# A change to a kernel

A Trainium2 kernel in Tile for eight cores. Each change is traced through the code before it is run; then its result is given, and at the end why.

## The inputs

From the reference program:

~~~python
kernel_name = 'mk_adaln_d2_jaxref_r8_ca90e5'
~~~

The reference program's inputs, by name, type and shape, before any split over the cores:

~~~text
L0_attn_hidden_states: bfloat16 [8, 256, 128]
L0_attn_Wq: bfloat16 [128, 128]
L0_attn_bq: bfloat16 [128]
L0_attn_Wv: bfloat16 [128, 128]
L0_attn_bv: bfloat16 [128]
L0_attn_anomaly_matrix: bfloat16 [128, 128]
L0_ffn_router_w: bfloat16 [128, 8]
L0_ffn_router_b: bfloat16 [8]
L0_ffn_sw1: bfloat16 [128, 256]
L0_ffn_sb1: bfloat16 [256]
L0_ffn_sw2: bfloat16 [256, 128]
L0_ffn_sb2: bfloat16 [128]
L0_ffn_rw1: bfloat16 [8, 128, 256]
L0_ffn_rb1: bfloat16 [8, 256]
L0_ffn_rw2: bfloat16 [8, 256, 128]
L0_ffn_rb2: bfloat16 [8, 128]
L0_c: bfloat16 [8, 128]
L0_wmod: bfloat16 [128, 768]
L1_attn_Wq: bfloat16 [128, 128]
L1_attn_bq: bfloat16 [128]
L1_attn_Wk: bfloat16 [128, 128]
L1_attn_bk: bfloat16 [128]
L1_attn_Wv: bfloat16 [128, 128]
L1_attn_bv: bfloat16 [128]
L1_attn_temperature: bfloat16 [16, 1, 1]
L1_ffn_gate_w: bfloat16 [8, 128]
L1_ffn_w_gate: bfloat16 [8, 128, 176]
L1_ffn_w_up: bfloat16 [8, 128, 176]
L1_ffn_w_down: bfloat16 [8, 176, 128]
L1_ffn_sw_gate: bfloat16 [128, 176]
L1_ffn_sw_up: bfloat16 [128, 176]
L1_ffn_sw_down: bfloat16 [176, 128]
L1_ffn_shared_gate_w: bfloat16 [1, 128]
L1_c: bfloat16 [8, 128]
L1_wmod: bfloat16 [128, 768]
~~~

## The kernel

This version passes the check below.

~~~python
import ml_dtypes
import numpy as np
import concourse.tile as tile
from concourse import mybir
F32 = mybir.dt.float32
F16 = mybir.dt.float16
BF16 = mybir.dt.bfloat16
AF = mybir.ActivationFunctionType
ALU = mybir.AluOpType
AX = mybir.AxisListType
CORES = ("core_a", "core_b", "hbm")
def input_shard_spec():
    return {
        "L0_attn_hidden_states": (CORES, None, None),
        "L0_c": (CORES, None),
        "L1_c": (CORES, None),
    }
def kernel(tc: tile.TileContext, ins: dict, outs: list) -> None:
    nc = tc.nc
    V, T, G, SP = nc.vector, nc.tensor, nc.gpsimd, nc.sync
    out = outs[0]
    cst = np.zeros((128, 132), np.float32)
    cst[:, :128] = np.eye(128)
    for j in range(4):
        cst[:, 128 + j] = ((np.arange(128) % 32) // 8 == j).astype(np.float32)
    cb = np.zeros((128, 256), np.float32)
    cb[:, :128] = np.eye(128)
    cb[:16, 128:256] = (np.arange(128)[None, :] // 8 == np.arange(16)[:, None]).astype(np.float32)
    cb_d = nc.inline_tensor(cb.astype(ml_dtypes.bfloat16), name="cb")
    s9 = np.repeat(np.eye(9), 128, axis=1)
    s9_d = nc.inline_tensor(s9.astype(ml_dtypes.bfloat16), name="s9")
    cst_d = nc.inline_tensor(cst, name="cst")
    with tc.sbuf_pool(name="sb", bufs=1) as sb, tc.sbuf_pool(name="wk", bufs=3) as wk, tc.psum_pool(
        name="ps", bufs=2
    ) as ps:
        def A(shape, dt=F32):
            return ps.tile(shape, dt, tag="a", name="a", bufs=4)
        def B(shape, dt=F32):
            return ps.tile(shape, dt, tag="b", name="b", bufs=3)
        class ActQueue:
            def __init__(self, eng):
                self.eng, self.cur, self.since = eng, None, []
            def table(self, name):
                ld = self.eng.preload_act_table_set(name)
                for p in self.since:
                    tc.add_manual_dep(
                        ld.ins,
                        p.name,
                        mybir.DependencyInfo(mybir.DependencyClass.NoSync, mybir.DependencyReason.DATA),
                        reason="table",
                    )
                self.cur, self.since = ld.ins, [ld.ins]
            def _do(self, f, *a, after=None, **k):
                with tc.issue_after(after.ins if after is not None else self.cur):
                    r = f(*a, **k)
                self.since.append(r.ins)
                return r
            def activation(self, *a, **k):
                return self._do(self.eng.activation, *a, **k)
            def copy(self, *a, **k):
                return self._do(self.eng.copy, *a, **k)
            def mul(self, *a, **k):
                return self._do(self.eng.mul, *a, **k)
        S = ActQueue(nc.scalar)
        S.table("natural_log_exp_and_others")
        def load(name, shape, src, eng=SP, dt=BF16):
            t = sb.tile(shape, dt, name=name)
            eng.dma_start(out=t[:], in_=src)
            return t
        def col(ap):
            return ap.rearrange("(p o) -> p o", o=1)
        def row(ap):
            return ap.rearrange("(o p) -> o p", o=1)
        x_sb = load("x_sb", [128, 2, 128], ins["L0_attn_hidden_states"][0].rearrange("(p j) d -> p j d", j=2))
        c0 = load("c0", [128, 1], ins["L0_c"][:, :].rearrange("o p -> p o"))
        wm0 = load("wm0", [128, 768], ins["L0_wmod"][:, :])
        cs = load("cs", [128, 132], cst_d[:, :], dt=F32)
        ident = cs[:, 0:128]
        am0 = load("am0", [128, 128], ins["L0_attn_anomaly_matrix"][:, :])
        wq0 = load("wq0", [128, 128], ins["L0_attn_Wq"][:, :])
        cbt = load("cbt", [128, 256], cb_d[:, :])
        identb = cbt[:, 0:128]
        c1 = load("c1", [128, 1], ins["L1_c"][:, :].rearrange("o p -> p o"))
        wv0 = load("wv0", [128, 128], ins["L0_attn_Wv"][:, :])
        w1 = sb.tile([128, 9, 256], BF16, name="w1")
        w2 = sb.tile([128, 9, 2, 128], BF16, name="w2")
        SP.dma_start(out=w1[:, 8, :], in_=ins["L0_ffn_sw1"][:, :])
        SP.dma_start(out=w1[:, 0:8, :], in_=ins["L0_ffn_rw1"][:, :, :].rearrange("e d h -> d e h"))
        SP.dma_start(out=w2[:, 8, :, :], in_=ins["L0_ffn_sw2"][:, :].rearrange("(p c) d -> p c d", c=2))
        SP.dma_start(out=w2[:, 0:8, :, :], in_=ins["L0_ffn_rw2"][:, :, :].rearrange("e (p c) d -> p e c d", c=2))
        wm1 = load("wm1", [128, 768], ins["L1_wmod"][:, :])
        wqkv = sb.tile([128, 384], BF16, name="wqkv")
        for i, n in enumerate(("k", "v", "q")):
            SP.dma_start(out=wqkv[:, i * 128 : (i + 1) * 128], in_=ins["L1_attn_W" + n][:, :])
        wg = sb.tile([128, 9, 176], BF16, name="wg")
        wu = sb.tile([128, 9, 176], BF16, name="wu")
        wd = sb.tile([88, 9, 2, 128], BF16, name="wd")
        SP.dma_start(out=wg[:, 0:8, :], in_=ins["L1_ffn_w_gate"][:, :, :].rearrange("e d h -> d e h"))
        SP.dma_start(out=wg[:, 8, :], in_=ins["L1_ffn_sw_gate"][:, :])
        SP.dma_start(out=wu[:, 0:8, :], in_=ins["L1_ffn_w_up"][:, :, :].rearrange("e d h -> d e h"))
        SP.dma_start(out=wu[:, 8, :], in_=ins["L1_ffn_sw_up"][:, :])
        SP.dma_start(out=wd[:, 0:8, :, :], in_=ins["L1_ffn_w_down"][:, :, :].rearrange("e (p c) d -> p e c d", c=2))
        SP.dma_start(out=wd[:, 8, :, :], in_=ins["L1_ffn_sw_down"][:, :].rearrange("(p c) d -> p c d", c=2))
        sel9 = load("sel9", [9, 9, 128], s9_d[:, :].rearrange("e (a b) -> e a b", a=9))
        bq0 = load("bq0", [128, 1], col(ins["L0_attn_bq"][:]), G)
        bv0 = load("bv0", [1, 128], row(ins["L0_attn_bv"][:]), G)
        rwr = load("rwr", [128, 8], ins["L0_ffn_router_w"][:, :], G)
        rbr = load("rbr", [1, 8], row(ins["L0_ffn_router_b"][:]), G)
        rows = sb.tile([9, 3, 128], BF16, name="rows")
        rb1 = rows[:, 0:2, :].rearrange("e a b -> e (a b)")
        G.dma_start(out=rb1[0:8, :], in_=ins["L0_ffn_rb1"][:, :])
        G.dma_start(out=rb1[8:9, :], in_=row(ins["L0_ffn_sb1"][:]))
        G.dma_start(out=rows[0:8, 2, :], in_=ins["L1_ffn_gate_w"][:, :])
        G.dma_start(out=rows[8:9, 2, :], in_=ins["L1_ffn_shared_gate_w"][:, :])
        b2 = sb.tile([9, 128], BF16, name="b2")
        G.dma_start(out=b2[0:8, :], in_=ins["L0_ffn_rb2"][:, :])
        G.dma_start(out=b2[8:9, :], in_=row(ins["L0_ffn_sb2"][:]))
        temp = load("temp", [16, 1], ins["L1_attn_temperature"][:, 0, :], G)
        brow = sb.tile([1, 384], BF16, name="brow")
        for i, n in enumerate(("k", "v", "q")):
            G.dma_start(out=brow[:, i * 128 : (i + 1) * 128], in_=row(ins["L1_attn_b" + n][:]))
        eps = sb.tile([128, 3], F32, name="eps")
        V.memset(eps[:, 2:3], 1e-9)
        V.memset(eps[:, 0:1], 1e-5)
        V.memset(eps[:, 1:2], 1e-18)
        onesb = sb.tile([128, 256], BF16, name="onesb")
        V.memset(onesb[:], 1.0)
        o01 = sb.tile([128, 2, 2], F32, name="o01")
        V.memset(o01[:, :, 0], 0.0)
        V.memset(o01[:, :, 1], 1.0)
        ones32 = sb.tile([128, 128], F32, name="ones32")
        V.memset(ones32[:], 1.0)
        wps = ps.tile([128, 256], F32, tag="w", name="w", bufs=1)
        def warm(n, after=None):
            def go():
                for _ in range(n):
                    T.matmul(wps[:], onesb[:, 0:128], onesb[:], start=True, stop=True)
            if after is None:
                go()
            else:
                with tc.issue_after(after.ins):
                    go()
        warm(15)
        def silu_col(c, nm, after=None):
            e = sb.tile([128, 1], F32, name="sl" + nm)
            S.activation(e[:], c[:], AF.Exp, scale=-1.0, after=after)
            V.tensor_scalar(e[:], e[:], 1.0, None, op0=ALU.add)
            V.reciprocal(e[:], e[:])
            V.tensor_tensor(e[:], e[:], c[:], op=ALU.mult)
            return e
        def hilo_col(e, nm):
            hc = sb.tile([128, 2], BF16, name="hc" + nm)
            V.tensor_copy(hc[:, 0:1], e[:])
            t = V.tensor_tensor(hc[:, 1:2], e[:], hc[:, 0:1], op=ALU.subtract)
            return hc, t
        def mod_cols(wm, hl, nm):
            mc = B([128, 2, 2])
            for i, k in enumerate((0, 1, 3, 4)):
                for t in range(2):
                    T.matmul(mc[:, i // 2, i % 2 : i % 2 + 1], wm[:, k * 128 : (k + 1) * 128], hl[:, t : t + 1], start=t == 0, stop=t == 1)
            m = sb.tile([128, 2, 2], F32, name="mc" + nm)
            V.tensor_tensor(m[:], mc[:], o01[:], op=ALU.add)
            return m
        def gate_rows(wm, hl):
            mb = B([128, 2, 128])
            for i, k in enumerate((2, 5)):
                for t in range(2):
                    T.matmul(mb[:, i, :], hl[:, t, :], wm[:, k * 128 : (k + 1) * 128], start=t == 0, stop=t == 1)
            return mb
        def ln_T(x, nm, table=None, split=True):
            st = wk.tile([128, 2, 6], F32, name="ln_st")
            mv = sb.tile([128, 2, 2], F32, name="mv" + nm)
            rs = sb.tile([128, 2], F32, name="rs" + nm)
            for j in range(2):
                V.bn_stats(st[:, j, :], x[:, j, :])
            for j in range(2):
                V.bn_aggr(mv[:, j, :], st[:, j, :])
            S.activation(rs[:], mv[:, :, 1], AF.Ln, bias=eps[:, 0:1])
            S.activation(rs[:], rs[:], AF.Exp, scale=-0.5)
            if table:
                S.table(table)
            xn = sb.tile([128, 2, 128], F32, name="xn" + nm)
            tp = [B([128, 128]) for _ in range(2)] if split else [B([128, 256])]
            for j in range(2):
                V.tensor_scalar(xn[:, j, :], x[:, j, :], mv[:, j, 0:1], rs[:, j : j + 1], op0=ALU.subtract, op1=ALU.mult)
                t = T.transpose(tp[j][:] if split else tp[0][:, j * 128 : (j + 1) * 128], xn[:, j, :], ident)
            warm(5, t)
            return tp if split else tp[0]
        isq = float(1.0 / np.sqrt(128.0))
        st0 = sb.tile([128, 2, 6], F32, name="st0")
        mv0 = sb.tile([128, 2, 2], F32, name="mva")
        rs0 = sb.tile([128, 2], F32, name="rsa")
        for j in range(2):
            V.bn_stats(st0[:, j, :], x_sb[:, j, :])
        sl0 = silu_col(c0, "0")
        for j in range(2):
            V.bn_aggr(mv0[:, j, :], st0[:, j, :])
        hc0, last_hc = hilo_col(sl0, "0")
        S.activation(rs0[:], mv0[:, :, 1], AF.Ln, bias=eps[:, 0:1])
        S.activation(rs0[:], rs0[:], AF.Exp, scale=-0.5)
        mc0 = mod_cols(wm0, hc0, "0")
        xn = sb.tile([128, 2, 128], F32, name="xna")
        tp = [B([128, 128]) for _ in range(2)]
        for j in range(2):
            with tc.issue_after(last_hc.ins):
                V.tensor_scalar(xn[:, j, :], x_sb[:, j, :], mv0[:, j, 0:1], rs0[:, j : j + 1], op0=ALU.subtract, op1=ALU.mult)
            T.transpose(tp[j][:], xn[:, j, :], ident)
        bps = A([128, 128])
        T.matmul(bps[:], am0[:], wq0[:], start=True, stop=True)
        hT = sb.tile([128, 256], F32, name="hT")
        sq = sb.tile([128, 256], F32, name="sq")
        for j in range(2):
            o, q = slice(j * 128, j * 128 + 128), slice(128 - j * 128, 256 - j * 128)
            last_h = V.tensor_scalar(hT[:, o], tp[j][:], mc0[:, 0, 1:2], mc0[:, 0, 0:1], op0=ALU.mult, op1=ALU.add)
            S.activation(sq[:, q], tp[1 - j][:], AF.Square, scale=mc0[:, 0, 1:2], bias=mc0[:, 0, 0:1])
        ssb = A([128, 256])
        for j in (1, 0):
            T.matmul(ssb[:, j * 128 : j * 128 + 128], ones32[:], sq[:, j * 128 : j * 128 + 128], start=True, stop=True)
        bhl = sb.tile([128, 2, 128], BF16, name="bhl")
        S.copy(bhl[:, 0, :], bps[:])
        last_b = V.tensor_tensor(bhl[:, 1, :], bps[:], bhl[:, 0, :], op=ALU.subtract)
        gps = A([128, 129])
        for t in range(2):
            T.matmul(gps[:, 0:128], wq0[:], bhl[:, t, :], start=t == 0, stop=t == 1)
        for t in range(2):
            tm = T.matmul(gps[:, 128:129], bhl[:, t, :], bq0[:], start=t == 0, stop=t == 1)
        warm(3, tm)
        nb = sb.tile([128, 256], F32, name="nb")
        S.activation(nb[:], ssb[:], AF.Ln, bias=eps[:, 1:2])
        S.activation(nb[:], nb[:], AF.Exp, scale=0.5)
        gsb = sb.tile([128, 129], F32, name="gsb")
        V.tensor_scalar(gsb[:], gps[:], isq, None, op0=ALU.mult)
        rb = sb.tile([128, 256], F32, name="rb")
        S.activation(rb[:], nb[:], AF.Ln, bias=eps[:, 2:3])
        last_rb = S.activation(rb[:], rb[:], AF.Exp, scale=-1.0)
        yps = A([128, 256])
        t = T.matmul(yps[:], gsb[:, 0:128], hT[:], start=True, stop=True)
        warm(12, t)
        hl0 = sb.tile([128, 2, 128], BF16, name="hl0")
        with tc.issue_after(last_b.ins):
            V.tensor_scalar(hl0[:, 0, :], ones32[:], sl0[:, 0:1], None, op0=ALU.mult)
            V.scalar_tensor_tensor(hl0[:, 1, :], ones32[:], sl0[:, 0:1], hl0[:, 0, :], op0=ALU.mult, op1=ALU.subtract)
        mb = gate_rows(wm0, hl0)
        ng = sb.tile([128, 256], F32, name="ng")
        V.tensor_scalar(ng[:], nb[:], 1e-9, gsb[:, 128:129], op0=ALU.add, op1=ALU.mult)
        yT = sb.tile([128, 256], F32, name="yT")
        V.tensor_tensor(yT[:], yps[:], ng[:], op=ALU.add)
        sT = sb.tile([128, 256], F32, name="sT")
        last_s = V.tensor_tensor(sT[:], hT[:], rb[:], op=ALU.mult)
        gt0 = sb.tile([128, 2, 128], F32, name="gt0")
        gg0 = sb.tile([128, 2, 128], F32, name="gg0")
        with tc.issue_after(last_s.ins):
            V.tensor_scalar(gt0[:], mb[:], 0.0, 0.5, op0=ALU.is_ge, op1=ALU.subtract)
        scp = [A([128, 256]) for _ in range(2)]
        for i in range(2):
            t = T.matmul(scp[i][:], yT[:, i * 128 : (i + 1) * 128], sT[:], start=True, stop=True)
        nrm = sb.tile([128, 2], F32, name="nrm")
        rbc = sb.tile([128, 2], F32, name="rbc")
        ssc = B([128, 2])
        for j in range(2):
            T.matmul(ssc[:, j : j + 1], sq[:, j * 128 : (j + 1) * 128], ones32[:, 0:1], start=True, stop=True)
        S.activation(nrm[:], ssc[:], AF.Ln, bias=eps[:, 1:2], after=last_rb)
        S.activation(nrm[:], nrm[:], AF.Exp, scale=0.5)
        S.activation(rbc[:], nrm[:], AF.Ln, bias=eps[:, 2:3])
        S.activation(rbc[:], rbc[:], AF.Exp, scale=-1.0)
        identh = sb.tile([128, 128], F16, name="identh")
        wvT = sb.tile([128, 128], F32, name="wvT")
        wvp = B([128, 128], BF16)
        T.transpose(wvp[:], wv0[:], identb)
        with tc.issue_after(last_b.ins):
            V.tensor_copy(identh[:], identb)
            V.tensor_copy(wvT[:], wvp[:])
        P0 = sb.tile([128, 2, 256], F16, name="P0")
        z0 = sb.tile([128, 2], F32, name="z0")
        m0 = sb.tile([128, 2], F32, name="m0")
        ptp = [A([128, 2, 128], F16) for _ in range(2)]
        PT = sb.tile([128, 2, 256], F16, name="PT")
        vps = B([128, 2, 128])
        v0 = sb.tile([128, 2, 128], F16, name="v0")
        for j in range(2):
            T.matmul(vps[:, j, :], sT[:, j * 128 : (j + 1) * 128], wvT[:], start=True, stop=False)
            t = T.matmul(vps[:, j, :], onesb[0:1, 0:128], bv0[:], start=False, stop=True)
        warm(1, t)
        last_m = last_s
        for i in range(2):
            with tc.issue_after(last_m.ins):
                V.tensor_reduce(out=m0[:, i : i + 1], in_=scp[i][:], op=ALU.max, axis=AX.X, negate=True)
            last_m = V.tensor_tensor(m0[:, i : i + 1], m0[:, i : i + 1], rbc[:, i : i + 1], op=ALU.mult)
            last_pc = S.activation(P0[:, i, :], scp[i][:], AF.Exp, bias=m0[:, i : i + 1], scale=rbc[:, i : i + 1], accum_out=z0[:, i : i + 1])
            for k in range(2):
                t = T.transpose(ptp[i][:, k, :], P0[:, i, k * 128 : (k + 1) * 128], identh[:])
        with tc.issue_after(last_m.ins):
            V.scalar_tensor_tensor(gg0[:], mb[:], 4.0, gt0[:], op0=ALU.mult, op1=ALU.mult)
            V.scalar_tensor_tensor(gg0[:], gg0[:], 0.5, gt0[:], op0=ALU.max, op1=ALU.mult)
            V.tensor_tensor(v0[:], vps[:], gg0[:, 0:1, :].to_broadcast([128, 2, 128]), op=ALU.mult)
        rz = sb.tile([128, 2], F32, name="rz")
        x1 = sb.tile([128, 2, 128], F32, name="x1")
        for i in range(2):
            V.reciprocal(rz[:, i : i + 1], z0[:, i : i + 1])
        for i in range(2):
            last_p = V.tensor_copy(PT[:, :, i * 128 : (i + 1) * 128], ptp[i][:])
            V.tensor_tensor(rz[:, i : i + 1], rz[:, i : i + 1], nrm[:, i : i + 1], op=ALU.mult)
            cps = B([128, 128])
            for k in range(2):
                last_ctx = t = T.matmul(cps[:], PT[:, k, i * 128 : (i + 1) * 128], v0[:, k, :], start=k == 0, stop=k == 1)
            last_x1 = V.scalar_tensor_tensor(x1[:, i, :], cps[:], rz[:, i : i + 1], x_sb[:, i, :], op0=ALU.mult, op1=ALU.add)
        warm(10, t)
        rtp = A([128, 3, 10], BF16)
        with tc.issue_after(last_ctx.ins):
            for c in range(2):
                T.transpose(rtp[:, c, 0:9], rb1[:, c::2], identb[0:9, 0:9])
            T.transpose(rtp[:, 2, 0:9], rows[:, 2, :], identb[0:9, 0:9])
        w2g = sb.tile([128, 18, 128], F16, name="w2g")
        b2g = sb.tile([9, 128], F32, name="b2g")
        for lo, hi in ((0, 4), (16, 18), (4, 10), (10, 16)):
            G.tensor_tensor(
                w2g[:, lo:hi, :],
                w2[:].rearrange("p e c d -> p (e c) d")[:, lo:hi, :],
                gg0[:, 1:2, :].to_broadcast([128, hi - lo, 128]),
                op=ALU.mult,
            )
            if lo == 16:
                G.tensor_tensor(b2g[:], b2[:], gg0[0:9, 1, :], op=ALU.mult)
        def route(l, nm, renorm):
            mx = sb.tile([128, 2, 8], F32, name="mx" + nm)
            for j in range(2):
                V.max(out=mx[:, j, :], in_=l[:, j, 0:8])
            l8 = l[:, :, 0:8]
            d = sb.tile([128, 2, 8], F32, name="d" + nm)
            V.tensor_tensor(d[:], l8, mx[:, :, 0:1].to_broadcast([128, 2, 8]), op=ALU.subtract)
            S.activation(d[:], d[:], AF.Tanh, scale=0.5)
            msk = sb.tile([128, 2, 8], F32, name="k" + nm)
            V.tensor_tensor(msk[:], l8, mx[:, :, 1:2].to_broadcast([128, 2, 8]), op=ALU.is_ge)
            den = sb.tile([128, 2, 8], F32, name="n" + nm)
            V.tensor_scalar(den[:], d[:], -1.0, 1.0, op0=ALU.mult, op1=ALU.add)
            V.reciprocal(den[:], den[:])
            e = sb.tile([128, 2, 8], F32, name="e" + nm)
            V.scalar_tensor_tensor(e[:], d[:], 1.0, den[:], op0=ALU.add, op1=ALU.mult)
            em = sb.tile([128, 2, 8], F32, name="em" + nm)
            V.tensor_tensor(em[:], e[:], msk[:], op=ALU.mult)
            z = sb.tile([128, 2, 1], F32, name="z" + nm)
            V.tensor_reduce(out=z[:, :, 0], in_=em[:] if renorm else e[:], op=ALU.add, axis=AX.X)
            V.reciprocal(z[:], z[:])
            w = sb.tile([128, 2, 9], F32, name="w" + nm)
            V.tensor_tensor(w[:, :, 0:8], em[:], z[:].to_broadcast([128, 2, 8]), op=ALU.mult)
            return w
        def mod_T(tp, m, nm):
            h16 = sb.tile([128, 256], F16, name="h16" + nm)
            for j in range(2):
                sl = slice(j * 128, (j + 1) * 128)
                if j == 0:
                    V.tensor_scalar(h16[:, sl], tp[j][:], m[:, 1:2], m[:, 0:1], op0=ALU.mult, op1=ALU.add)
                else:
                    S.activation(h16[:, sl], tp[j][:], AF.Identity, scale=m[:, 1:2], bias=m[:, 0:1])
            return h16
        def copy_T(tp, nm):
            x32 = sb.tile([128, 256], F32, name="x32" + nm)
            for j in range(2):
                t = V.tensor_copy(x32[:, j * 128 : (j + 1) * 128], tp[j][:])
            return x32, t
        def router_prep(m, rw, nm, after, brow_=None):
            k = rw.shape[-1]
            rm = sb.tile([128, k], F32, name="rm" + nm)
            rf = sb.tile([128, k], F32, name="rf" + nm)
            sbc = sb.tile([128, 128], F32, name="sbc" + nm)
            rb_ = sb.tile([128, 1, k], F32, name="rb" + nm)
            S.mul(sbc[:], ones32[:], m[:, 0:1], after=after)
            S.copy(rf[:], rw, after=after)
            S.mul(rm[:], rw, m[:, 1:2], after=after)
            bp = A([128, k])
            with tc.issue_after(last_ctx.ins):
                T.matmul(bp[:], sbc[:], rf[:], start=True, stop=brow_ is None)
                if brow_ is not None:
                    T.matmul(bp[:], onesb[0:1, 0:128], brow_, start=False, stop=True)
            return rm, rb_, bp
        rm0, rb0, bp0 = router_prep(mc0[:, 1, :], rwr[:], "0", last_pc, rbr[:])
        def router_logits(x32, rm, rb_, nm, nw):
            k = rm.shape[-1]
            lg = B([128, 2, k])
            for j in range(2):
                t = T.matmul(lg[:, j, :], x32[:, j * 128 : (j + 1) * 128], rm[:], start=True, stop=True)
            warm(nw, t)
            l = sb.tile([128, 2, k], F32, name="lr" + nm)
            V.tensor_tensor(l[:], lg[:], rb_[:].to_broadcast([128, 2, k]), op=ALU.add)
            return l
        def prep1(after):
            with tc.issue_after(after.ins):
                mc1 = mod_cols(wm1, hc1, "1")
            mb1 = gate_rows(wm1, hl1)
            tps = A([128, 1])
            bkp = A([128, 128])
            with tc.issue_after(last_ctx.ins):
                T.matmul(tps[:], cbt[0:16, 128:256], temp[:], start=True, stop=True)
                T.matmul(bkp[:], onesb[0:1, 0:128], brow[:, 0:128], start=True, stop=True)
            bkb = sb.tile([128, 128], F32, name="bkb")
            S.copy(bkb[:], bkp[:])
            tcol = sb.tile([128, 1], F32, name="tcol")
            S.copy(tcol[:], tps[:])
            tmk = sb.tile([128, 4], F32, name="tmk")
            with tc.issue_after(after.ins):
                V.tensor_tensor(tmk[:], cs[:, 128:132], tcol[:].to_broadcast([128, 4]), op=ALU.mult)
            return mc1, mb1, bkb, tmk
        tp = ln_T(x1, "b", "gelu_and_others")
        h16 = mod_T(tp, mc0[:, 1, :], "b")
        x32, last_c = copy_T(tp, "b")
        S.copy(rb0[:, 0, :], bp0[:])
        rcol = sb.tile([128, 2, 9], F32, name="rcol")
        S.copy(rcol[:], rtp[:, 0:2, 0:9])
        rcolb = sb.tile([128, 9], BF16, name="rcolb")
        S.copy(rcolb[:], rtp[:, 2, 0:9])
        with tc.issue_after(last_c.ins):
            sl1 = silu_col(c1, "1", last_rb)
            hc1, _ = hilo_col(sl1, "1")
        hf1 = sb.tile([128, 128], F32, name="hf1")
        hl1 = sb.tile([128, 2, 128], BF16, name="hl1")
        G.tensor_scalar(hf1[:], ones32[:], sl1[:, 0:1], None, op0=ALU.mult)
        G.tensor_copy(hl1[:, 0, :], hf1[:])
        G.tensor_tensor(hl1[:, 1, :], hf1[:], hl1[:, 0, :], op=ALU.subtract)
        mc1, mb1, bkb, tmk = prep1(last_c)
        x2 = sb.tile([128, 2, 128], F32, name="x2")
        wr0 = None
        for n, e in enumerate([0, 1, 2, 3, 8, 4, 5, 6, 7]):
            up = A([128, 2, 256])
            a1 = wk.tile([128, 2, 256], F16, name="a1", bufs=6)
            for c in range(2):
                T.matmul(up[:, c, :], w1[:, e, c::2], h16[:], start=True, stop=True)
            for c in range(2):
                last_g = S.activation(a1[:, c, :], up[:, c, :], AF.Gelu, bias=rcol[:, c, e : e + 1])
            if n == 0:
                r = sb.tile([128, 2, 128], F32, name="gr1")
                S.copy(r[:], mb1[:], after=last_g)
                t = sb.tile([128, 2, 128], F32, name="gt1")
                G.tensor_scalar(t[:], r[:], 0.0, 0.5, op0=ALU.is_ge, op1=ALU.subtract)
                b = sb.tile([128, 2, 128], F32, name="gb1")
                G.tensor_tensor(b[:], r[:], t[:], op=ALU.mult)
                G.tensor_scalar(b[:], b[:], 4.0, 0.5, op0=ALU.mult, op1=ALU.max)
                gg1 = sb.tile([128, 2, 128], F32, name="gg1")
                G.tensor_tensor(gg1[:], b[:], t[:], op=ALU.mult)
                dga = sb.tile([128, 128], F32, name="dga")
                G.tensor_tensor(dga[:], ident, gg1[:, 0, :], op=ALU.mult)
                wdg = sb.tile([88, 18, 128], F16, name="wdg")
                G.tensor_tensor(wdg[:], wd[:].rearrange("p e c d -> p (e c) d"), gg1[0:88, 1:2, :].to_broadcast([88, 18, 128]), op=ALU.mult)
                lr0 = router_logits(x32, rm0, rb0, "0", 0)
                wr0 = route(lr0, "r0", False)
                V.memset(wr0[:, :, 8], 1.0)
            if e == 8:
                wtp = B([9, 256])
                for j in range(2):
                    T.transpose(wtp[:, j * 128 : (j + 1) * 128], wr0[:, j, :], ident)
                wT = sb.tile([9, 256], F32, name="wT")
                V.tensor_copy(wT[:], wtp[:])
            dn = B([128, 2, 128])
            for j in range(2):
                for c in range(2):
                    t = T.matmul(dn[:, j, :], a1[:, c, j * 128 : (j + 1) * 128], w2g[:, 2 * e + c, :], start=c == 0, stop=c == 1 and e != 8)
                if e == 8:
                    T.matmul(dn[:, j, :], wT[:, j * 128 : (j + 1) * 128], b2g[:], start=False, stop=True)
            if e == 8:
                V.tensor_tensor(x2[:], dn[:], x2[:], op=ALU.add)
            else:
                xin = x1 if n == 0 else x2
                for j in range(2):
                    V.scalar_tensor_tensor(x2[:, j, :], dn[:, j, :], wr0[:, j, e : e + 1], xin[:, j, :], op0=ALU.mult, op1=ALU.add)
        rm1, rb1_, bp1 = router_prep(mc1[:, 1, :], rcolb[:], "1", last_g)
        S.copy(rb1_[:, 0, :], bp1[:])
        S.table("natural_log_exp_and_others")
        warm(10, t)
        tp = ln_T(x2, "c")
        h16 = mod_T(tp, mc1[:, 0, :], "c")
        v1 = sb.tile([128, 2, 128], F16, name="v1")
        k16 = sb.tile([128, 2, 128], F16, name="k16")
        km = sb.tile([128, 4, 2, 128], F16, name="km")
        for j in range(2):
            kp = B([128, 128])
            T.matmul(kp[:], h16[:, j * 128 : (j + 1) * 128], wqkv[:, 0:128], start=True, stop=True)
            V.tensor_tensor(k16[:, j, :], kp[:], bkb[:], op=ALU.add)
        for j in range(2):
            vp = B([128, 128])
            T.matmul(vp[:], h16[:, j * 128 : (j + 1) * 128], wqkv[:, 128:256], start=True, stop=False)
            T.matmul(vp[:], onesb[0:1, 0:128], brow[:, 128:256], start=False, stop=True)
            S.copy(v1[:, j, :], vp[:])
        qp = B([128, 256])
        T.matmul(qp[:], wqkv[:, 256:384], h16[:], start=True, stop=False)
        T.matmul(qp[:], brow[:, 256:384], onesb[0:1, :], start=False, stop=True)
        for m in range(4):
            V.tensor_scalar(km[:, m, :, :], k16[:], tmk[:, m : m + 1], None, op0=ALU.mult)
        qT = sb.tile([128, 2, 128], F32, name="qT")
        S.copy(qT[:].rearrange("p a b -> p (a b)"), qp[:])
        opsT = B([128, 2, 128])
        qs = sb.tile([128, 2, 128], BF16, name="qs")
        hs = [4 * g + m for m in range(4) for g in range(4)]
        WIDE = (1, 3, 5, 7, 9, 11, 13)
        st = {}
        def head_max(n):
            g, m = hs[n] // 4, hs[n] % 4
            r = slice(32 * g, 32 * g + 32)
            ap = A([128, 2, 256])
            for p1 in range(2):
                t = T.matmul(ap[:, p1, :], km[r, m, p1, :], v1[r, :, :].rearrange("p a b -> p (a b)"), start=True, stop=True)
            if n >= 10:
                warm(10 if n == 15 else 1, t)
            nm = wk.tile([128, 2], F32, name="nm", bufs=4)
            V.tensor_reduce(out=nm[:], in_=ap[:], op=ALU.max, axis=AX.X, negate=True)
            st[n] = (ap, nm)
        def head_exp(n):
            ap, nm = st[n]
            pe = wk.tile([128, 2, 256], BF16, name="pe", bufs=9)
            z = wk.tile([128, 2], F32, name="zz", bufs=9)
            zu = None
            if n in WIDE:
                for u in range(2):
                    S.activation(pe[:, u, :], ap[:, u, :], AF.Exp, bias=nm[:, u : u + 1])
                zt = wk.tile([128, 2, 128], BF16, name="zt")
                G.tensor_tensor(zt[:], pe[:, :, 0:128], pe[:, :, 128:256], op=ALU.add)
                zu = wk.tile([128, 2, 64], F32, name="zu", bufs=5)
                G.tensor_tensor(zu[:], zt[:, :, 0:64], zt[:, :, 64:128], op=ALU.add)
            else:
                for u in range(2):
                    S.activation(pe[:, u, :], ap[:, u, :], AF.Exp, bias=nm[:, u : u + 1], accum_out=z[:, u : u + 1])
            st[n] = (pe, z, zu)
        def head_norm(n):
            pe, z, zu = st[n]
            if n in WIDE:
                V.tensor_reduce(out=z[:], in_=zu[:], op=ALU.add, axis=AX.X)
            V.reciprocal(z[:], z[:])
            hc = slice(8 * hs[n], 8 * hs[n] + 8)
            (V if n >= 14 else G).tensor_tensor(qs[:, :, hc], qT[:, :, hc], z[:].unsqueeze(2).to_broadcast([128, 2, 8]), op=ALU.mult)
            st[n] = pe
        def head_out(n):
            pe = st.pop(n)
            hc = slice(8 * hs[n], 8 * hs[n] + 8)
            for j in range(2):
                for p1 in range(2):
                    t = T.matmul(opsT[:, j, hc], pe[:, p1, j * 128 : (j + 1) * 128], qs[:, p1, hc], start=p1 == 0, stop=p1 == 1)
            if 12 <= n < 15:
                warm(2, t)
        for n in range(16 + 7):
            for lag, f in ((0, head_max), (2, head_exp), (5, head_norm), (7, head_out)):
                if 0 <= n - lag < 16:
                    f(n - lag)
        oT = sb.tile([128, 2, 128], F32, name="oT")
        x3 = sb.tile([128, 2, 128], F32, name="x3")
        for j in range(2):
            S.copy(oT[:, j, :], opsT[:, j, :])
        for j in range(2):
            x3p = B([128, 128])
            t = T.matmul(x3p[:], oT[:, j, :], dga[:], start=True, stop=True)
            V.tensor_tensor(x3[:, j, :], x3p[:], x2[:, j, :], op=ALU.add)
        warm(10, t)
        tp = ln_T(x3, "d", "silu_and_others")
        h16 = mod_T(tp, mc1[:, 1, :], "d")
        x32, _ = copy_T(tp, "d")
        sl = sb.tile([88, 9, 2, 256], F16, name="sl")
        mls = sb.tile([88, 9, 2, 256], F16, name="mls")
        NU = 3
        def gate_proj(e):
            gp = A([128, 2, 256])
            for c in range(2):
                T.matmul(gp[0:88, c, :], wg[:, e, c::2], h16[:], start=True, stop=True)
            S.activation(sl[:, e, :, :], gp[0:88, :, :], AF.Silu)
        def up_proj(e, src):
            up = B([128, 2, 256])
            for c in range(2):
                T.matmul(up[0:88, c, :], wu[:, e, c::2], src, start=True, stop=True)
            return up
        def plain(e):
            up = up_proj(e, h16[:])
            with tc.issue_after(wlast.ins):
                V.tensor_tensor(mls[:, e, :, :], up[0:88], sl[:, e, :, :], op=ALU.mult)
        gate_proj(0)
        lr1 = router_logits(x32, rm1, rb1_, "1", 0)
        gate_proj(1)
        mx = sb.tile([128, 2, 8], F32, name="mx1")
        for j in range(2):
            V.max(out=mx[:, j, :], in_=lr1[:, j, 0:8])
        tw = sb.tile([128, 2, 2], F32, name="tw")
        V.tensor_tensor(tw[:, :, 0:1], mx[:, :, 0:1], mx[:, :, 1:2], op=ALU.subtract)
        V.tensor_copy(tw[:, :, 1:2], lr1[:, :, 8:9])
        S.activation(tw[:], tw[:], AF.Tanh, scale=0.5)
        m1 = sb.tile([128, 2, 8], F32, name="m1")
        m2 = sb.tile([128, 2, 8], F32, name="m2")
        V.tensor_tensor(m1[:], lr1[:, :, 0:8], mx[:, :, 0:1].to_broadcast([128, 2, 8]), op=ALU.is_ge)
        V.tensor_tensor(m2[:], lr1[:, :, 0:8], mx[:, :, 1:2].to_broadcast([128, 2, 8]), op=ALU.is_ge)
        V.scalar_tensor_tensor(m1[:], m2[:], -0.5, m1[:], op0=ALU.mult, op1=ALU.add)
        wr1 = sb.tile([128, 2, 9], F32, name="wr1")
        V.tensor_tensor(wr1[:, :, 0:8], m1[:], tw[:, :, 0:1].to_broadcast([128, 2, 8]), op=ALU.mult)
        V.tensor_scalar(wr1[:, :, 8:9], tw[:, :, 1:2], 0.5, 0.5, op0=ALU.mult, op1=ALU.add)
        wlast = V.scalar_tensor_tensor(wr1[:, :, 0:8], m2[:], 0.5, wr1[:, :, 0:8], op0=ALU.mult, op1=ALU.add)
        dn = ps.tile([128, 2, 128], F32, tag="w", name="w", bufs=1)
        hw = sb.tile([128, 9, 256], F16, name="hw")
        wbs = sb.tile([128, 9, 256], F16, name="wbs")
        def weights(e0, k):
            wb = A([128, 2, 256])
            for i in range(k):
                T.matmul(wb[:, i, :], sel9[:, e0 + i, :], wT1[:], start=True, stop=True)
            S.copy(wbs[:, e0 : e0 + k, :], wb[:, 0:k, :])
            for e in range(e0, e0 + k):
                if e >= NU:
                    G.tensor_tensor(hw[:, e, :], wbs[:, e, :], h16[:], op=ALU.mult)
        def weigh(e):
            V.tensor_tensor(mls[:, e, :, :], mls[:, e, :, :], wbs[0:88, e : e + 1, :].to_broadcast([88, 2, 256]), op=ALU.mult)
        def weighted(e):
            up = up_proj(e, hw[:, e, :])
            if e in (4, 6):
                us = wk.tile([88, 2, 256], F16, name="us")
                S.copy(us[:], up[0:88])
                V.tensor_tensor(mls[:, e, :, :], us[:], sl[:, e, :, :], op=ALU.mult)
            else:
                V.tensor_tensor(mls[:, e, :, :], up[0:88], sl[:, e, :, :], op=ALU.mult)
        def down(e):
            for j in range(2):
                for c in range(2):
                    T.matmul(
                        dn[:, j, :],
                        mls[:, e, c, j * 128 : (j + 1) * 128],
                        wdg[:, 2 * e + c, :],
                        start=e == 0 and c == 0 and j == 0,
                        stop=e == 8 and c == 1 and j == 1,
                    )
        gate_proj(2)
        plain(0)
        gate_proj(3)
        wtp = A([9, 256])
        for j in range(2):
            T.transpose(wtp[:, j * 128 : (j + 1) * 128], wr1[:, j, :], ident)
        wT1 = sb.tile([9, 256], F16, name="wT1")
        V.tensor_copy(wT1[:], wtp[:])
        plain(1)
        weights(3, 2)
        gate_proj(4)
        plain(2)
        weights(5, 2)
        weighted(3)
        gate_proj(5)
        weights(0, 2)
        weighted(4)
        weigh(0)
        down(0)
        gate_proj(6)
        weights(7, 2)
        weighted(5)
        weigh(1)
        down(1)
        down(3)
        weights(2, 1)
        gate_proj(7)
        weighted(6)
        down(4)
        gate_proj(8)
        weigh(2)
        down(2)
        weighted(7)
        down(5)
        weighted(8)
        down(6)
        down(7)
        down(8)
        mine = sb.tile([128, 256], BF16, name="mine")
        every = sb.tile([128, 8, 256], BF16, name="every")
        V.tensor_tensor(mine[:], dn[:].rearrange("p a b -> p (a b)"), x3[:].rearrange("p a b -> p (a b)"), op=ALU.add)
        halves = [slice(0, 64), slice(64, 128)]
        with tc.collective(replica_groups=[list(range(8))], shared_outs=[every[:]], sems=2) as cc:
            for i, h in enumerate(halves):
                cc.remote_dma_broadcast_einops(every[h], mine[h, :], remote_sem=cc.sems[i], repeat="R p f -> S p R f")
            for i, h in enumerate(halves):
                cc.wait_inc(cc.sems[i], 16, acquire=[every[h]])
                SP.dma_start(out=out.rearrange("r (p j) d -> p r (j d)", j=2)[h], in_=every[h])
~~~

## The check

Each version is built for the chip and then run in the instruction-level simulator with its race detector on. The run must end, and the outputs must be finite and agree with the reference within bounds. A version can fail by a data race, a semaphore race, a deadlock, NaN or inf, wrong values, a read of memory that it has not written, or a refusal by the build. The simulator fills memory that was never written with NaN and refuses most reads of bytes that still belong to an earlier tile. Tile gives a tile its slot at its first write; tiles of one tag take their slots in the order in which the code first writes them, while other ready work may be reordered; a deadlock over slots is found when the kernel is built.

## Change 1, to the kernel above

~~~diff
--- before.py
+++ after.py
@@ -27,7 +27,7 @@
     cb[:, :128] = np.eye(128)
     cb[:16, 128:256] = (np.arange(128)[None, :] // 8 == np.arange(16)[:, None]).astype(np.float32)
     cb_d = nc.inline_tensor(cb.astype(ml_dtypes.bfloat16), name="cb")
-    s9 = np.repeat(np.eye(9), 128, axis=1)
+    s9 = np.repeat(np.eye(128, 9), 128, axis=1)
     s9_d = nc.inline_tensor(s9.astype(ml_dtypes.bfloat16), name="s9")
     cst_d = nc.inline_tensor(cst, name="cst")
     with tc.sbuf_pool(name="sb", bufs=1) as sb, tc.sbuf_pool(name="wk", bufs=3) as wk, tc.psum_pool(
@@ -101,7 +101,7 @@
         SP.dma_start(out=wu[:, 8, :], in_=ins["L1_ffn_sw_up"][:, :])
         SP.dma_start(out=wd[:, 0:8, :, :], in_=ins["L1_ffn_w_down"][:, :, :].rearrange("e (p c) d -> p e c d", c=2))
         SP.dma_start(out=wd[:, 8, :, :], in_=ins["L1_ffn_sw_down"][:, :].rearrange("(p c) d -> p c d", c=2))
-        sel9 = load("sel9", [9, 9, 128], s9_d[:, :].rearrange("e (a b) -> e a b", a=9))
+        sel9 = load("sel9", [128, 9, 128], s9_d[:, :].rearrange("e (a b) -> e a b", a=9))
         bq0 = load("bq0", [128, 1], col(ins["L0_attn_bq"][:]), G)
         bv0 = load("bv0", [1, 128], row(ins["L0_attn_bv"][:]), G)
         rwr = load("rwr", [128, 8], ins["L0_ffn_router_w"][:, :], G)
@@ -130,6 +130,8 @@
         V.memset(o01[:, :, 1], 1.0)
         ones32 = sb.tile([128, 128], F32, name="ones32")
         V.memset(ones32[:], 1.0)
+        wT1 = sb.tile([128, 256], F16, name="wT1")
+        V.memset(wT1[:], 0.0)
         wps = ps.tile([128, 256], F32, tag="w", name="w", bufs=1)
         def warm(n, after=None):
             def go():
@@ -153,8 +155,8 @@
             V.tensor_copy(hc[:, 0:1], e[:])
             t = V.tensor_tensor(hc[:, 1:2], e[:], hc[:, 0:1], op=ALU.subtract)
             return hc, t
-        def mod_cols(wm, hl, nm):
-            mc = B([128, 2, 2])
+        def mod_cols(wm, hl, nm, tag=B):
+            mc = tag([128, 2, 2])
             for i, k in enumerate((0, 1, 3, 4)):
                 for t in range(2):
                     T.matmul(mc[:, i // 2, i % 2 : i % 2 + 1], wm[:, k * 128 : (k + 1) * 128], hl[:, t : t + 1], start=t == 0, stop=t == 1)
@@ -381,12 +383,11 @@
                 t = T.matmul(lg[:, j, :], x32[:, j * 128 : (j + 1) * 128], rm[:], start=True, stop=True)
             warm(nw, t)
             l = sb.tile([128, 2, k], F32, name="lr" + nm)
-            V.tensor_tensor(l[:], lg[:], rb_[:].to_broadcast([128, 2, k]), op=ALU.add)
-            return l
+            t = V.tensor_tensor(l[:], lg[:], rb_[:].to_broadcast([128, 2, k]), op=ALU.add)
+            return l, t
         def prep1(after):
             with tc.issue_after(after.ins):
-                mc1 = mod_cols(wm1, hc1, "1")
-            mb1 = gate_rows(wm1, hl1)
+                mc1 = mod_cols(wm1, hc1, "1", A)
             tps = A([128, 1])
             bkp = A([128, 128])
             with tc.issue_after(last_ctx.ins):
@@ -399,7 +400,7 @@
             tmk = sb.tile([128, 4], F32, name="tmk")
             with tc.issue_after(after.ins):
                 V.tensor_tensor(tmk[:], cs[:, 128:132], tcol[:].to_broadcast([128, 4]), op=ALU.mult)
-            return mc1, mb1, bkb, tmk
+            return mc1, bkb, tmk
         tp = ln_T(x1, "b", "gelu_and_others")
         h16 = mod_T(tp, mc0[:, 1, :], "b")
         x32, last_c = copy_T(tp, "b")
@@ -408,15 +409,6 @@
         S.copy(rcol[:], rtp[:, 0:2, 0:9])
         rcolb = sb.tile([128, 9], BF16, name="rcolb")
         S.copy(rcolb[:], rtp[:, 2, 0:9])
-        with tc.issue_after(last_c.ins):
-            sl1 = silu_col(c1, "1", last_rb)
-            hc1, _ = hilo_col(sl1, "1")
-        hf1 = sb.tile([128, 128], F32, name="hf1")
-        hl1 = sb.tile([128, 2, 128], BF16, name="hl1")
-        G.tensor_scalar(hf1[:], ones32[:], sl1[:, 0:1], None, op0=ALU.mult)
-        G.tensor_copy(hl1[:, 0, :], hf1[:])
-        G.tensor_tensor(hl1[:, 1, :], hf1[:], hl1[:, 0, :], op=ALU.subtract)
-        mc1, mb1, bkb, tmk = prep1(last_c)
         x2 = sb.tile([128, 2, 128], F32, name="x2")
         wr0 = None
         for n, e in enumerate([0, 1, 2, 3, 8, 4, 5, 6, 7]):
@@ -427,6 +419,37 @@
             for c in range(2):
                 last_g = S.activation(a1[:, c, :], up[:, c, :], AF.Gelu, bias=rcol[:, c, e : e + 1])
             if n == 0:
+                lr0, last_l = router_logits(x32, rm0, rb0, "0", 0)
+                wr0 = route(lr0, "r0", False)
+                with tc.issue_after(last_l.ins):
+                    sl1 = silu_col(c1, "1", last_rb)
+                    hc1, _ = hilo_col(sl1, "1")
+                hf1 = sb.tile([128, 128], F32, name="hf1")
+                hl1 = sb.tile([128, 2, 128], BF16, name="hl1")
+                G.tensor_scalar(hf1[:], ones32[:], sl1[:, 0:1], None, op0=ALU.mult)
+                G.tensor_copy(hl1[:, 0, :], hf1[:])
+                G.tensor_tensor(hl1[:, 1, :], hf1[:], hl1[:, 0, :], op=ALU.subtract)
+                mc1, bkb, tmk = prep1(last_l)
+            if n == 2:
+                wtp = B([9, 256])
+                for j in range(2):
+                    T.transpose(wtp[:, j * 128 : (j + 1) * 128], wr0[:, j, :], ident)
+                wT = sb.tile([9, 256], F32, name="wT")
+                V.tensor_copy(wT[:], wtp[:])
+            dn = B([128, 2, 128])
+            for j in range(2):
+                for c in range(2):
+                    t = T.matmul(dn[:, j, :], a1[:, c, j * 128 : (j + 1) * 128], w2g[:, 2 * e + c, :], start=c == 0, stop=c == 1 and e != 8)
+                if e == 8:
+                    T.matmul(dn[:, j, :], wT[:, j * 128 : (j + 1) * 128], b2g[:], start=False, stop=True)
+            if e == 8:
+                V.tensor_tensor(x2[:], dn[:], x2[:], op=ALU.add)
+            else:
+                xin = x1 if n == 0 else x2
+                for j in range(2):
+                    V.scalar_tensor_tensor(x2[:, j, :], dn[:, j, :], wr0[:, j, e : e + 1], xin[:, j, :], op0=ALU.mult, op1=ALU.add)
+            if n == 2:
+                mb1 = gate_rows(wm1, hl1)
                 r = sb.tile([128, 2, 128], F32, name="gr1")
                 S.copy(r[:], mb1[:], after=last_g)
                 t = sb.tile([128, 2, 128], F32, name="gt1")
@@ -440,27 +463,6 @@
                 G.tensor_tensor(dga[:], ident, gg1[:, 0, :], op=ALU.mult)
                 wdg = sb.tile([88, 18, 128], F16, name="wdg")
                 G.tensor_tensor(wdg[:], wd[:].rearrange("p e c d -> p (e c) d"), gg1[0:88, 1:2, :].to_broadcast([88, 18, 128]), op=ALU.mult)
-                lr0 = router_logits(x32, rm0, rb0, "0", 0)
-                wr0 = route(lr0, "r0", False)
-                V.memset(wr0[:, :, 8], 1.0)
-            if e == 8:
-                wtp = B([9, 256])
-                for j in range(2):
-                    T.transpose(wtp[:, j * 128 : (j + 1) * 128], wr0[:, j, :], ident)
-                wT = sb.tile([9, 256], F32, name="wT")
-                V.tensor_copy(wT[:], wtp[:])
-            dn = B([128, 2, 128])
-            for j in range(2):
-                for c in range(2):
-                    t = T.matmul(dn[:, j, :], a1[:, c, j * 128 : (j + 1) * 128], w2g[:, 2 * e + c, :], start=c == 0, stop=c == 1 and e != 8)
-                if e == 8:
-                    T.matmul(dn[:, j, :], wT[:, j * 128 : (j + 1) * 128], b2g[:], start=False, stop=True)
-            if e == 8:
-                V.tensor_tensor(x2[:], dn[:], x2[:], op=ALU.add)
-            else:
-                xin = x1 if n == 0 else x2
-                for j in range(2):
-                    V.scalar_tensor_tensor(x2[:, j, :], dn[:, j, :], wr0[:, j, e : e + 1], xin[:, j, :], op0=ALU.mult, op1=ALU.add)
         rm1, rb1_, bp1 = router_prep(mc1[:, 1, :], rcolb[:], "1", last_g)
         S.copy(rb1_[:, 0, :], bp1[:])
         S.table("natural_log_exp_and_others")
@@ -497,8 +499,8 @@
             ap = A([128, 2, 256])
             for p1 in range(2):
                 t = T.matmul(ap[:, p1, :], km[r, m, p1, :], v1[r, :, :].rearrange("p a b -> p (a b)"), start=True, stop=True)
-            if n >= 10:
-                warm(10 if n == 15 else 1, t)
+            if n == 15:
+                warm(14, t)
             nm = wk.tile([128, 2], F32, name="nm", bufs=4)
             V.tensor_reduce(out=nm[:], in_=ap[:], op=ALU.max, axis=AX.X, negate=True)
             st[n] = (ap, nm)
@@ -532,8 +534,6 @@
             for j in range(2):
                 for p1 in range(2):
                     t = T.matmul(opsT[:, j, hc], pe[:, p1, j * 128 : (j + 1) * 128], qs[:, p1, hc], start=p1 == 0, stop=p1 == 1)
-            if 12 <= n < 15:
-                warm(2, t)
         for n in range(16 + 7):
             for lag, f in ((0, head_max), (2, head_exp), (5, head_norm), (7, head_out)):
                 if 0 <= n - lag < 16:
@@ -568,7 +568,7 @@
             with tc.issue_after(wlast.ins):
                 V.tensor_tensor(mls[:, e, :, :], up[0:88], sl[:, e, :, :], op=ALU.mult)
         gate_proj(0)
-        lr1 = router_logits(x32, rm1, rb1_, "1", 0)
+        lr1, _ = router_logits(x32, rm1, rb1_, "1", 0)
         gate_proj(1)
         mx = sb.tile([128, 2, 8], F32, name="mx1")
         for j in range(2):
@@ -589,12 +589,13 @@
         dn = ps.tile([128, 2, 128], F32, tag="w", name="w", bufs=1)
         hw = sb.tile([128, 9, 256], F16, name="hw")
         wbs = sb.tile([128, 9, 256], F16, name="wbs")
-        def weights(e0, k):
+        def weights(*es):
             wb = A([128, 2, 256])
-            for i in range(k):
-                T.matmul(wb[:, i, :], sel9[:, e0 + i, :], wT1[:], start=True, stop=True)
-            S.copy(wbs[:, e0 : e0 + k, :], wb[:, 0:k, :])
-            for e in range(e0, e0 + k):
+            for i, e in enumerate(es):
+                T.matmul(wb[:, i, :], sel9[:, e, :], wT1[:], start=True, stop=True)
+            step = es[-1] - es[0] if len(es) == 2 else 1
+            S.copy(wbs[:, es[0] : es[-1] + 1 : step, :], wb[:, 0 : len(es), :])
+            for e in es:
                 if e >= NU:
                     G.tensor_tensor(hw[:, e, :], wbs[:, e, :], h16[:], op=ALU.mult)
         def weigh(e):
@@ -623,36 +624,35 @@
         wtp = A([9, 256])
         for j in range(2):
             T.transpose(wtp[:, j * 128 : (j + 1) * 128], wr1[:, j, :], ident)
-        wT1 = sb.tile([9, 256], F16, name="wT1")
-        V.tensor_copy(wT1[:], wtp[:])
+        V.tensor_copy(wT1[0:9, :], wtp[:])
+        gate_proj(4)
         plain(1)
-        weights(3, 2)
-        gate_proj(4)
         plain(2)
-        weights(5, 2)
+        weights(3, 4)
+        weights(0, 1)
+        gate_proj(5)
+        weights(2, 5)
+        weigh(0)
+        gate_proj(6)
         weighted(3)
-        gate_proj(5)
-        weights(0, 2)
+        weigh(1)
+        weights(6, 7)
+        down(0)
+        gate_proj(7)
         weighted(4)
-        weigh(0)
-        down(0)
-        gate_proj(6)
-        weights(7, 2)
+        weigh(2)
+        down(1)
+        weights(8)
         weighted(5)
-        weigh(1)
-        down(1)
+        gate_proj(8)
+        down(2)
         down(3)
-        weights(2, 1)
-        gate_proj(7)
         weighted(6)
         down(4)
-        gate_proj(8)
-        weigh(2)
-        down(2)
+        down(5)
         weighted(7)
-        down(5)
+        down(6)
         weighted(8)
-        down(6)
         down(7)
         down(8)
         mine = sb.tile([128, 256], BF16, name="mine")
~~~

### Trace

1. The hunks, in order.
 - `s9`: `np.eye(128, 9)` repeated, giving [128, 1152]. The DRAM constant grows.
 - `sel9`: tile [9, 9, 128] becomes [128, 9, 128].
 - `wT1`: allocated early as [128, 256] F16, with `V.memset(wT1[:], 0.0)`.
 - `mod_cols`: takes a pool function `tag`, default `B`.
 - `router_logits`: returns `l, t`.
 - `prep1`: `mod_cols(..., "1", A)`; `gate_rows` leaves; returns three values.
 - The block before the expert loop (`sl1`, `hc1`, `hf1`, `hl1`, `prep1`) is removed.
 - Expert loop: at `n == 0` come the router, `route`, the `sl1` chain and `prep1`. At `n == 2` come `wtp`/`wT` before the down product, and `mb1`, `gg1`, `dga`, `wdg` after it. The old blocks are removed, with their `V.memset(wr0[:, :, 8], 1.0)`.
 - `head_max`/`head_out`: warm-up matmuls are changed or dropped.
 - `lr1, _`: unpacks the pair.
 - `weights(*es)`: arbitrary pairs through a stepped slice.
 - Tail: a new order of `gate_proj`, `weights`, `weigh`, `weighted`, `down`; `wT1[0:9, :]` is the copy's target.

2. `sel9` and `wT1`. The view "e (a b) -> e a b" with a=9 gives [128, 9, 128], matching the tile. The matmul `T.matmul(wb[:, i, :], sel9[:, e, :], wT1[:], ...)` contracts 128 partitions. Rows 9..127 of `sel9` are zero because `np.eye(128, 9)` has ones only at (k, k), k < 9. Rows 9..127 of `wT1` are zero from the memset, so there is no 0·NaN. Rows 0..8 are rewritten by `V.tensor_copy(wT1[0:9, :], wtp[:])` before `weights(3, 4)`. The bytes per partition are unchanged (9·128·2 and 256·2). Closed.

3. `router_logits` has two callers, `lr0, last_l = ...` and `lr1, _ = ...`; both unpack. `last_l` is a Vector instruction, so `tc.issue_after(last_l.ins)` adds edges only for Vector instructions. The Exp in `silu_col` keeps `after=last_rb`, which is earlier. No cycle arises.

4. Do the PSUM slots lock? Banks: tag a 4, b 3, w 1, eight in all. First writes of tag a: `rtp`, `bp0`, `up` of n=0, `mc` of `prep1`, `tps`, `bkp`, `up` of n=1. `mc` needs the slot of an older tile; `rtp` and `bp0` are read by Scalar copies placed before the loop. `up` of n=0 is read by two Gelus that wait on no later tile of the tag. `mc`, `tps` and `bkp` are read by `m`, `tcol` and `bkb` inside `prep1`. First writes of tag b: `lg`, `dn` (n=0), `dn` (n=1), `wtp`, `dn` (n=2), `mb`. `lg` is consumed by the add. `dn` of n=0 waits on `wr0`, which comes from `lg`. `mb` is copied into `gr1` after `last_g`, the Gelu of n=2, already in the code. No cycle.

5. Names across the loop. At n=2 `t` becomes the SBUF tile `gt1`. It is next assigned by matmuls of n=3 and so on to n=8, before `warm(10, t)` uses it as an instruction. `mc1`, `bkb`, `tmk` are bound at n=0 and used after the loop. `gg1`, `dga` and `wdg` are bound at n=2 and used later. Closed.

6. Who writes the router weights? `route` has `w = sb.tile([128, 2, 9], F32, name="w" + nm)` and then `V.tensor_tensor(w[:, :, 0:8], em[:], ...)`. That covers columns 0..7 of each j. Column 8, the shared expert's weight for the bias row, was written by `V.memset(wr0[:, :, 8], 1.0)`, which stood after `wr0 = route(lr0, "r0", False)`. The diff removes that line. Does it come back? The added `n == 0` block goes from `wr0 = route(lr0, "r0", False)` straight to `with tc.issue_after(last_l.ins):`. The `n == 2` block opens with `wtp = B([9, 256])`. No hunk touches `route`. The other write to column 8 is `wr1[:, :, 8:9]`, a different tile. So `wr0[:, j, 8]` has no writer.

7. Is column 8 read? At n=0 and n=1, `wr0[:, j, e : e + 1]` uses e=0 and e=1, both written. At n=2, `T.transpose(wtp[:, j * 128 : (j + 1) * 128], wr0[:, j, :], ident)` reads all nine columns, and column 8 becomes row 8 of `wtp`. The tile is in pool `sb` with bufs=1 and its own name, so its bytes are not a reused slot of an earlier tile; they hold the simulator's NaN fill. The Trainium skill's tensor engine page describes a PE transpose as a pass of the data against an identity, so row 8 comes out NaN either way. `V.tensor_copy(wT[:], wtp[:])` carries it into `wT[8, :]`.

8. Does the NaN reach an output? At n=4, e=8: `T.matmul(dn[:, j, :], wT[:, j * 128 : (j + 1) * 128], b2g[:], start=False, stop=True)` contracts nine rows, row 8 included. Every element of `dn` takes NaN·b2g[8, d], which is NaN. `V.tensor_tensor(x2[:], dn[:], x2[:], op=ALU.add)` puts it in all of `x2`, and from there it passes through `ln_T(x2, "c")` to `x3`, `mine` and `out`. Nothing masks it.

9. `weights(*es)`. (3, 4): step 1, slice 3:5. (0, 1): 0:2. (2, 5): step 3, slice 2:6:3, experts 2 and 5; only 5 gets `hw`. (6, 7): 6:8. (8): step 1, 8:9. Each two-expert source is `wb[:, 0:2, :]`; shapes agree.

10. Tail order. `weigh(0)`, `weigh(1)` and `weigh(2)` follow `plain` and their `weights`. `weighted(3..8)` each follow their `gate_proj` and `hw`. `down` runs 0, 1, ..., 8: `start` only at e=0, j=0, c=0 and `stop` at e=8. The second half j=1 of e=0 finds its bits cleared by that first matmul, as the Trainium skill's PSUM page says, and overwrites. The group closes correctly.

11. Warm-up changes touch only `wps`, which nothing reads. `warm(14, t)` at n=15 comes before `dn` takes tag w. No effect on values.

12. Weighing. The slot orders, the stepped copies and the widened selector hold up. The lost memset is certain on every schedule: column 8 of `wr0` is read at n=2 and never written. It could be called an unwritten read; the bytes are fresh and hold the NaN fill, so the likely forecast is NaN on the way, first seen around `wtp`/`wT`.

Verdict before the run: it produces NaN or inf (chance of passing: 2 in 100).

### Result

The version produced NaN or inf.

~~~text
concourse.bass_interp.WorkerFailure: Worker process crashed during simulation: 1 (exit code 1), 2 (exit code 1), 3 (exit code 1), 4 (exit code 1), 5 (exit code 1), 6 (exit code 1), 7 (exit code 1), 8 (exit code 1)
Worker 1 raised bass_rust.NonfiniteError: b_509 has 256 nan elements, 11.11111111111111%
(The other workers' errors are in this exception's `raised`, and on stderr.)
~~~

## Trying a fix

Steps 6 and 7 found this fault. Worker 1's b_509 has 256 NaN elements, 11.11% of 2304: one row of the [9, 256] tile `wtp`, its row 8. A repair can supply ones in `wr0[:, :, 8]` before the `n == 2` transposes; directly behind `route` suffices.

~~~diff
--- before.py
+++ after.py
@@ -422,4 +422,5 @@
                 lr0, last_l = router_logits(x32, rm0, rb0, "0", 0)
                 wr0 = route(lr0, "r0", False)
+                V.memset(wr0[:, :, 8], 1.0)
                 with tc.issue_after(last_l.ins):
                     sl1 = silu_col(c1, "1", last_rb)
~~~

The memset fills the only column that `route` leaves unwritten, so both transposes at `n == 2` read finite data and row 8 of `wT` is one, as the shared bias needs. It takes no new tile or PSUM slot and adds one Vector write. The remaining risk is a second fault that the NaN hid, in the moved `prep1`, the stepped copies of `weights` or the new tail order; the recount of slots and slices shows none. Chance of passing: 91 in 100.

The patched version passed the check.

The patched version passed, which confirms the missing ones in column 8 as the only fault that the check meets. The patch cures it by giving the column its writer, and gives up no part of the change. The moved blocks, stepped copies and new tail order were tested together, so none is proven alone, and the patched version was not run on a chip.

## Why change 1 failed

The rule comes from the check's description: memory never written holds NaN, so a tile transposed whole, with every row of the result then read, as `wtp` is here, needs a writer for every column. `route` writes only `w[:, :, 0:8]`. Before the change, `V.memset(wr0[:, :, 8], 1.0)` filled the rest at `n == 0`, ahead of the transposes at `e == 8`.

On a chip the harm is real by the code, though not run: row 8 of `wT` would carry whatever bytes SBUF held there, and the matmul against `b2g` would scale the shared expert's bias by them.

The trace in hindsight. Step 6 decided it, by looking for the dropped memset in the added blocks and finding no other writer of column 8; step 7 then followed the read to row 8 of `wtp`, and both hold. The NaN reaching `x2` and `out` in step 8 was not run, because the simulator stopped at the earlier tile. The patched version passes, so the slot orders of step 4, the selector of step 2 and the stepped copies of step 9 pass the check together.

To carry over. When a block is moved and its old copy deleted, list each write in the old copy and find it again in the new one, especially a separate memset that fills the column a helper such as `route` leaves unwritten.
